# A change to a kernel

A Trainium2 kernel in raw Bass. Each change is traced through the code before it is run; then its result is given, and at the end why.

## The inputs

From the reference program:

~~~python
kernel_name = 'mk_conv_preact_d2_conv_nchw32_f63137'
_drawn_inputs = setup_inputs
def setup_inputs(seed: int = 0):
    np.random.seed(seed)
    _w = jnp.asarray
    def _rec_inputs():
        import jax
        import jax.numpy as jnp
        _gk = jax.random.key(seed)
        x = 7.22e-05 + 1 * jax.random.normal(jax.random.fold_in(_gk, 1), (4, 32, 256, 256), jnp.float32)
        return x
    x = _rec_inputs()
    def _L0_conv_setup():
        import jax, jax.numpy as jnp
        import numpy as np
        PI = np.pi
        EPS_A = 0.0001
        def _frft_1d(x, a):
            a = jnp.clip(a, EPS_A, 2.0 - EPS_A)
            N = x.shape[-1]
            x = jnp.fft.ifftshift(x, axes=-1)
            alpha = a * PI / 2.0
            tan_a2 = jnp.tan(a * PI / 4.0)
            sin_a = jnp.sin(alpha)
            n = jnp.arange(N, dtype=jnp.float32) - N // 2
            c1 = jnp.exp(-1j * PI * n ** 2 * tan_a2 / N)
            c2 = jnp.exp(-1j * PI * n ** 2 / (N * sin_a))
            y = jnp.fft.ifft(jnp.fft.fft(x * c1, axis=-1) * c2, axis=-1)
            y = y * c1 / jnp.sqrt(jnp.abs(sin_a) + 1e-12)
            return jnp.fft.fftshift(y, axes=-1)
        def _frft2d(x, ax, ay):
            y = _frft_1d(x, ay)
            y = jnp.swapaxes(_frft_1d(jnp.swapaxes(y, -1, -2), ax), -1, -2)
            return y
        key = jax.random.key(seed)
        kx, = jax.random.split(key, 1)
        B, C, H, W = (4, 32, 256, 256)
        x = jax.random.normal(kx, (B, C, H, W), dtype=jnp.float32)
        alpha = jnp.float32(0.5)
        w = jnp.zeros((C, 2 * C), dtype=jnp.float32)
        w = w.at[jnp.arange(C), jnp.arange(C)].set(1.0)
        return {'x': x, 'alpha': alpha, 'w': w}
    _L0_conv_all = _L0_conv_setup()
    _L0_conv_in = {k: v for k, v in _L0_conv_all.items() if k in ('alpha', 'w', )}
    del _L0_conv_all
    def _L1_conv_setup():
        import jax, jax.numpy as jnp
        import numpy as np
        key = jax.random.key(seed)
        k1, k2 = jax.random.split(key)
        x = jax.random.normal(k1, (8, 32, 252, 252), dtype=jnp.float32)
        weight = jax.random.normal(k2, (32, 32, 5, 5), dtype=jnp.float32)
        return {'x': x, 'weight': weight}
    _L1_conv_all = _L1_conv_setup()
    _L1_conv_in = {k: v for k, v in _L1_conv_all.items() if k in ('weight', )}
    del _L1_conv_all
    return {
        "x": x,
        "L0_conv_alpha": _L0_conv_in["alpha"],
        "L0_conv_w": _L0_conv_in["w"],
        "L1_conv_weight": _L1_conv_in["weight"],
    }
def setup_inputs(seed=0):
    import zlib
    import numpy as np
    out = dict(_drawn_inputs(seed))
    spreads = {}
    factors = {}
    for name, (base, spread) in spreads.items():
        noise = np.random.default_rng([zlib.crc32(name.encode()), seed]).standard_normal(out[name].shape)
        drawn = base * np.exp(spread * noise) if base else spread * noise
        out[name] = jnp.asarray(drawn.astype(out[name].dtype))
    for name, factor in factors.items():
        out[name] = (out[name] * factor).astype(out[name].dtype)
    return out
~~~

## The kernel

This version passes the check below. Parts that the changes do not touch are left out, as marked.

~~~python
from contextlib import ExitStack
import numpy as np
import concourse.bass as bass
from concourse import mybir
P = 128
F32 = mybir.dt.float32
F16 = mybir.dt.float16
I32 = mybir.dt.int32
ALU = mybir.AluOpType
ACT = mybir.ActivationFunctionType
AX_X = mybir.AxisListType.X
PI = float(np.float32(np.pi))
# ... lines 13 to 15 left out
TWO_PI_A = 6.28125
TWO_PI_B = float(np.float32(2 * np.pi - TWO_PI_A))
TWO_PI_C = float(np.float32(2 * np.pi - TWO_PI_A - np.float64(np.float32(2 * np.pi - TWO_PI_A))))
# ... lines 19 to 24 stand in the diff
    B, C, H, W = x.shape
    Q = P // C
# ... lines 27 to 64 stand in the diff
        quadm = sb("quadm", [P, P])
        ones = sb("ones", [P, P])
        tiny = sb("tiny", [P, 1])
# ... lines 68 to 70 left out
        res = sb("res", [P, 4, 2, W])
# ... lines 72 to 74 left out
        convw_raw = sq[:, :].rearrange("p a b c w -> p (a b c w)")[:, 0:3 * KT * P]\
# ... lines 76 to 82 left out
        outs = sb("outs", [P, 2, 2, W])
        ang_s = sb("ang_s", [P, 3, 3])
        sc = sb("sc", [P, 16])
        bst1 = sb("bst1", [P, C, 6])
        mv1 = sb("mv1", [P, NPAIR, 2])
        gn1 = sb("gn1", [P, 6, NPAIR])
        bst2 = sb("bst2", [P, NBLK, 6])
        gn2 = sb("gn2", [P, 16])
# ... lines 91 to 96 left out
        S = {n: ctx.enter_context(nc.semaphore(n)) for n in names}
        raw_in = [S["raw_in0"], S["raw_in1"]]
        res_in = [S[f"res_in{i}"] for i in range(4)]
        x1_out = [S[f"x1_out{i}"] for i in range(4)]
        st_in = [S["st_in0"], S["st_in1"]]
        first_in = [S["first_in0"], S["first_in1"]]
        cv_out = [S["cv_out0"], S["cv_out1"]]
        x_rows = x.rearrange("b c (k p) w -> b p c k w", p=P)
        x_stat = x.rearrange("b c (p r) w -> b p c (r w)", p=P)
# ... lines 106 to 114 stand in the diff
        class Pair:
            def __init__(self, p, j, c, k):
                self.p, self.j, self.c, self.k = p, j, c, k
        def walk(eng, step, n, start, ahead):
            for u, pair in ((0, Pair(0, 0, 0, 0)), (1, None), (2, Pair(1, 1, 0, 0))):
                start(u)
                step(u, u, pair)
            with eng.Fori(0, 3) as i:
                for q in range(4):
                    step(4 * i + (q + 3), (q + 3) % 4,
                         Pair(4 * i + (q + 2), q % 2, 2 * i + (1 + q // 2), (1 + q // 2) % 2))
            for u in range(15, n + 3):
                ahead(u - 15)
                step(u, u % 4, {HALF - 1: Pair(HALF - 2, 0, HALF // 2 - 1, 1), HALF + 1: Pair(HALF - 1, 1, HALF // 2 - 1, 1)}.get(u))
# ... lines 129 to 143 stand in the diff
                return pair.c + (HALF // 2 * self.h + 1)
            def ended(self, u, pair):
                if not self.conv:
# ... lines 147 to 168 left out
        GCOL = ((0, 0, EW), (3 * EW, 1, OW))
        def gcol_part(j):
            base, first, n = GCOL[j]
            part = parts[:, j, :].rearrange("p (i n) -> p i n", i=2)[:, :, first:first + n]
# ... lines 173 to 178 left out
        block = ctx.enter_context(nc.Block())
        @block.sync
        def _(sp):
# ... lines 182 to 194 left out
            def load_raw(hf, g, k, free=False):
                if not free:
                    wait(sp, "raw_n", hf.pairs + g - 1)
                sp.dma_start(raw[:, k, :, :, :], x_rows[bass.ds(hf.b, 1), :, bass.ds(2 * g, 2), :, :]
                             .rearrange("b p c k w -> (b p) c k w")).then_inc(raw_in[k], 16)
            sp.wait_ge(S["primed"], 1)
            for g in range(C // 4):
                if g >= 2:
                    wait(sp, "st1_done", 4 * (g - 1))
                sp.dma_start(four_channels(g % 2), x_stat[0, :, 4 * g:4 * g + 4, :]).then_inc(first_in[g % 2], 16)
# ... lines 205 to 245 stand in the diff
                load_raw(hf, 0, 0, free=True)
            def ahead(hf, k):
                if hf and k in (1, 2):
                    load_raw(hf, k + 1, k - 1)
            def half(hf):
# ... lines 251 to 255 left out
                        load_raw(hf, 2 * i + (k + 4), k)
                if hf.h == 0 and hf.conv:
                    start_conv(b - 1)
# ... lines 259 to 265 stand in the diff
                    if e is not None:
                        load_chunk(b - 1, e)
                    if hf.stat(u) is not None:
                        load_stats(b + 1, u - 3)
# ... lines 270 to 279 stand in the diff
                            store_out(b - 1, c, k)
                    if isinstance(u, int) and u == 2 and after(hf):
                        pre(after(hf))
                walk(sp, step, hf.n, lambda k: None, lambda k: ahead(after(hf), k))
            def last():
# ... lines 285 to 287 left out
                with sp.Fori(0, HALF // 2 - 1) as i:
                    for e, buf in enumerate((x1t, x1t_more)):
                        load_chunk(B - 1, 2 * i + (e + 2), buf, 2)
                        for k in range(2):
                            store_out(B - 1, 2 * i + e, k)
                for e in (HALF - 2, HALF - 1):
# ... lines 294 to 300 stand in the diff
            batches(sp, half, last)
        @block.gpsimd
        def _(pool):
# ... lines 304 to 307 left out
            nc.gpsimd.memset(Gmid[:, :], 0.0).then_inc(S["setup_p"], 1)
            pool.wait_ge(S["gcol_hi"], 1)
            for j in range(2):
                part, hi, lo = gcol_part(j)
                ins = nc.gpsimd.tensor_tensor(lo, part, hi, ALU.subtract)
            ins.then_inc(S["gcol_lo"], 1)
# ... lines 314 to 332 left out
            def half(hf):
# ... lines 334 to 341 left out
                def step(u, s, pair):
                    if hf.has(u):
                        n = hf.blocks(u)
                        pool.wait_ge(S["sq_done"], hf.first + u + 1)
                        nc.gpsimd.tensor_tensor(sq[:, s % 2, 0, 0:n], sq[:, s % 2, 0, 0:n], sq[:, s % 2, 1, 0:n], ALU.add)\
                            .then_inc(S["sum_done"], 1)
                    if hf.has(u - 1):
                        v, t, m = u - 1, (s + 3) % 4, hf.blocks(u - 1)
                        pool.wait_ge(S["rec_done"], hf.first + v + 1)
                        nc.gpsimd.tensor_tensor(ang[:, t, 0:m], trf[:, t, 0:m, 0, :], sq[:, t % 2, 0, 0:m], ALU.mult)\
                            .then_inc(S["u_done"], 1)
                    if hf.has(u):
                        pool.wait_ge(S["r_done"], hf.first + u + 1)
                        nc.gpsimd.tensor_tensor(sq[:, s % 2, 0, 0:n], sq[:, s % 2, 1, 0:n], mag[:, s, 0:n], ALU.add)\
                            .then_inc(S["d_done"], 1)
                    e = hf.next_chunk(pair, 0)
                    if e is not None:
                        chunk_differences(hf.b - 1, e)
                    e = hf.next_chunk(pair, 1)
                    if e is not None:
                        chunk_lo(hf.b - 1, e, 1 - pair.k)
# ... lines 363 to 377 left out
        def _(act):
            A = nc.scalar
# ... lines 380 to 384 left out
            for j in range(2):
                part, hi, lo = gcol_part(j)
                ins = A.copy(hi, part)
            ins.then_inc(S["gcol_hi"], 1)
            act.wait_ge(S["gcol_lo"], 1)
            for j in range(2):
                _, hi, lo = gcol_part(j)
                for im, to in zip((hi[:, 1, :], lo[:, 1, :]), minus_im(j)):
                    ins = A.activation(to, im, ACT.Copy, scale=-1.0)
# ... lines 394 to 397 left out
            def root_of_variance2(cb):
                act.wait_ge(S["gn2_v"], cb * 4 + 3)
                A.activation(gn2[:, 5:6], gn2[:, 4:5], ACT.Sqrt).then_inc(S["gn2_a"], 1)
            def pair_hi(hf, g, k):
                wait(act, "raw_n", hf.pairs + g + 1)
                A.copy(split[:, k, 0], fold[:, k % 2]).then_inc(S["raw_hi"], 1)
            def normalise(hf, g, k):
                act.wait_ge(S["link1"], (hf.b + 1) * LINKS1)
                act.wait_ge(raw_in[k], (hf.pairs + g) * 8 + (16 - 8 * k))
                A.activation(raw[:, k, 1], raw[:, k, 1], ACT.Identity, bias=gn1[:, 5, bass.ds(g, 1)],
                             scale=gn1[:, 4, bass.ds(g, 1)]).then_inc(S["norm_done"], 1)
            def chunk_hi(cb, e, k, buf=x1t):
                act.wait_ge(S["xc_dif"], cb * HALF + e + 1)
# ... lines 411 to 417 stand in the diff
                if hf and k == 0:
                    normalise(hf, 0, 0)
                    normalise(hf, 1, 1)
                    pair_hi(hf, 0, 0)
                if hf and k == 1:
                    pair_hi(hf, 1, 1)
                if hf and k == 2:
                    normalise(hf, 2, 0)
# ... lines 426 to 433 stand in the diff
                    pair_hi(hf, g + AHEAD, (k + AHEAD) % 4)
                    if not isinstance(g, int) or g + AHEAD + 1 < NPAIR:
                        normalise(hf, g + (AHEAD + 1), (k + AHEAD + 1) % 2)
# ... lines 437 to 466 left out
                def step(u, s, pair):
                    c = hf.ended(u, pair)
                    if c is not None:
                        rows_out(hf.b - 1, c, 1)
                    if hf.has(u):
                        n = hf.blocks(u)
                        act.wait_ge(S["s2_mm"], hf.first + u + 1)
                        k = 2 * (s % 2)
                        A.copy(odd[:, s % 2, 0:n, :], psum[:, k:k + n, 2 * EW:512])
                        A.copy(trf[:, s, 0:n, :, 0:EW:EW - 1], psum[:, k:k + n, 0:2 * EW]
                               .rearrange("p j (i w) -> p j i w", i=2)[:, :, :, 0:EW:EW - 1]).then_inc(S["odd_done"], 1)
                    angle(u, s)
                    e = hf.next_chunk(pair, 1)
                    if e is not None:
                        chunk_hi(hf.b - 1, e, 1 - pair.k)
                    roots(u, s)
                    if pair is not None and hf.conv and pair.j:
                        rows_out(hf.b - 1, pair.c + HALF // 2 * hf.h, 0)
                def start(k):
                    if k == 2 and hf.h == 1 and hf.stats:
                        root_of_variance1(hf.b + 1)
# ... lines 488 to 504 left out
        def _(dve):
            V = nc.vector
            chain = [0]
            def link(ins):
                chain[0] += 1
                ins.then_inc(S["link"], 1)
                dve.wait_ge(S["link"], chain[0])
# ... lines 512 to 539 left out
            link(V.reciprocal(sc[:, 4:5], acc[:, 2:3]))
            link(V.tensor_tensor(sc[:, 5:6], acc[:, 1:2], sc[:, 4:5], ALU.mult))
            link(V.tensor_scalar(sc[:, 6:7], acc[:, 0:1], float(W), None, ALU.mult))
# ... lines 543 to 549 stand in the diff
            link(V.tensor_scalar(th[:, 0:2], th[:, 0:2], sc[:, 5:6], 1.0 / W, ALU.mult, ALU.mult))
            link(V.tensor_scalar(th[:, 4:260], th[:, 4:260], sc[:, 5:6], 1.0 / W, ALU.mult, ALU.mult))
            link(V.tensor_scalar(th[:, 2:4], th[:, 2:4], sc[:, 7:8], None, ALU.mult))
# ... lines 553 to 560 left out
            V.tensor_scalar(kk, kk, -1.0, HALF_PI, ALU.mult, ALU.add).then_inc(S["setup_v"], 1)
# ... lines 562 to 564 left out
            for t in range(2):
                for k in range(2):
                    V.tensor_scalar(kern[:, t, k, 0:256], dft[:, t, k, :], cos_[:, 2 + k:3 + k], None, ALU.mult)
                    ins = V.tensor_scalar(kern[:, t, k, 256:512], dft[:, t, k, :], sc[:, 10 + k:11 + k], None, ALU.mult)
# ... lines 569 to 580 left out
            for j, (t0, t1, ur, ui, gr, gi) in enumerate(work):
                V.tensor_scalar(t0, psum[:, j, 0:256], sc[:, 12 + j // 2:13 + j // 2], None, ALU.mult)
                ins = V.tensor_scalar(t1, psum[:, j, 0:256], sc[:, 14 + j // 2:15 + j // 2], None, ALU.mult)
            link(ins)
            for j, (t0, t1, ur, ui, gr, gi) in enumerate(work):
                V.scalar_tensor_tensor(ur, psum[:, j, 256:512], sc[:, 14 + j // 2:15 + j // 2], t0, ALU.mult, ALU.add)
                ins = V.scalar_tensor_tensor(ui, psum[:, j, 256:512], sc[:, 12 + j // 2:13 + j // 2], t1,
                                             ALU.mult, ALU.subtract)
            link(ins)
            for t0, t1, ur, ui, gr, gi in work:
# ... lines 591 to 593 left out
                ins = V.tensor_tensor(t0, ur, rs, ALU.mult)
            link(ins)
            for t0, t1, ur, ui, gr, gi in work:
                V.tensor_tensor(gr, gr, t1, ALU.add)
                ins = V.tensor_tensor(gi, gi, t0, ALU.subtract)
            ins.then_inc(S["parts_done"], 1)
            dve.wait_ge(S["parts_done"], 1)
# ... lines 601 to 616 stand in the diff
                    dve.wait_ge(st_in[k], (b - 1) * (16 * NPAIR) + 16 * p + 16)
                    V.bn_stats(bst1[:, bass.ds(2 * p + k, 1), :].rearrange("p c s -> p (c s)"), stat_in[:, k, :])\
                        .then_inc(S["st1_done"], 1)
            def link1(ins, b, n):
                ins.then_inc(S["link1"], 1)
                dve.wait_ge(S["link1"], b * LINKS1 + n)
            mean, var, w0, w1 = (gn1[:, n, :] for n in range(4))
            def spread1(b):
                dve.wait_ge(S["st1_done"], (b + 1) * C + PRIME["st1_done"])
                V.memset(gn1[:, 2:4, :], 0.0)
                for g in range(NPAIR):
                    ins = V.bn_aggr(mv1[:, g, :], bst1[:, 2 * g:2 * g + 2, :].rearrange("p c s -> p (c s)"))
                ins.then_inc(S["st1_v"], 1)
            def mean1(b):
# ... lines 631 to 633 left out
                V.tensor_tensor(w0, w0, w0, ALU.mult).then_inc(S["st1_v"], 1)
            def scale1(b):
# ... lines 636 to 641 left out
                link1(V.reciprocal(w0, w1), b, 3)
                link1(V.tensor_tensor(w0, w0, var, ALU.mult), b, 4)
# ... lines 644 to 650 stand in the diff
            mean1(0)
            scale1(0)
            def link2(ins, b, n):
                ins.then_inc(S["link2"], 1)
                dve.wait_ge(S["link2"], b * LINKS2 + n)
            def fold_pair(hf, g, k):
                dve.wait_ge(S["link1"], (hf.b + 1) * LINKS1)
                dve.wait_ge(raw_in[k], (hf.pairs + g) * 8 + (16 - 8 * k))
                V.tensor_scalar(raw[:, k, 0], raw[:, k, 0], gn1[:, 4, bass.ds(g, 1)], gn1[:, 5, bass.ds(g, 1)],
                                ALU.mult, ALU.add).then_inc(S["norm_own"], 1)
                wait(dve, "raw_lo", hf.pairs + g - 1)
# ... lines 662 to 668 left out
                V.tensor_copy(e[:, :, :, 0].rearrange("p f n -> p n f"), a[:, :, 0:P + 1:P]).then_inc(S["raw_n"], 1)
# ... lines 670 to 672 left out
            def normalise_x1(cb, e, buf=x1t, loads=None):
                dve.wait_ge(S["xc_in" if buf is x1t else "xc_more_in"], (cb * HALF + e + 1 if loads is None else loads) * 16)
                V.tensor_scalar(buf[:, 0:CB, 1:1 + W], buf[:, 0:CB, 1:1 + W], gn2[:, 11:12], gn2[:, 12:13],
                                ALU.mult, ALU.add).then_inc(S["xc_pad"], 1)
                dve.wait_ge(S["xc_pad"], cb * HALF + e + 1)
# ... lines 678 to 681 left out
            def add_middle(cb, c):
                dve.wait_ge(S["cv_mm"], cb * (3 * HALF) + 3 * c + 2)
                for k in range(2):
                    wait(dve, "cv_part", cb * NOUT + 2 * c + (k + 1))
                    V.scalar_tensor_tensor(outs[:, k], psum[:, 6, :].rearrange("p (j w) -> p j w", j=2), gn2[:, 9:10],
# ... lines 687 to 699 stand in the diff
                dve.wait_ge(S["gn2_v"], b * 4 + 2)
                V.scalar_tensor_tensor(gn2[:, 4:5], sums2[:, 2:3], EPS, gn2[:, 3:4], ALU.add, ALU.add)\
                    .then_inc(S["gn2_v"], 1)
# ... lines 703 to 727 stand in the diff
                V.tensor_scalar(convw[:, 0], convw_raw[:, :, :, :], gn2[:, 14:15], None, ALU.mult)\
                    .then_inc(S["w_ready"], 1)
                wait(dve, "w_ready", b * 2 + 1)
                V.scalar_tensor_tensor(convw[:, 1], convw_raw[:, :, :, :], gn2[:, 14:15], convw[:, 0],
                                       ALU.mult, ALU.subtract).then_inc(S["w_ready"], 1)
            def half(hf):
# ... lines 734 to 743 stand in the diff
                        product_lo(2 * g + e, (2 * k + e) % 4)
                parts = {1: mean2, 3: var2, 4: scale2, 5: factor2} if hf.h == 0 and hf.conv else {}
# ... lines 746 to 760 left out
                def step(u, s, pair):
                    c = hf.ended(u, pair)
                    if c is not None:
                        add_middle(b - 1, c)
                    if hf.has(u):
                        n, k = hf.blocks(u), 2 * (s % 2)
                        dve.wait_ge(S["odd_done"], hf.first + u + 1)
                        ev = psum[:, k:k + n, 0:2 * EW].rearrange("p j (i w) -> p j i w", i=2)[:, :, :, 1:EW - 1]
                        od = odd[:, s % 2, 0:n, :].rearrange("p j (i w) -> p j i w", i=2)
                        V.tensor_tensor(trf[:, s, 0:n, :, 1:EW - 1], ev, od, ALU.add)
                        V.tensor_tensor(trf[:, s, 0:n, :, W - 1:EW - 1:-1], ev, od, ALU.subtract).then_inc(S["y_free"], 1)
                    if hf.has(u - 1):
                        v, t, m = u - 1, (s + 3) % 4, hf.blocks(u - 1)
                        d = sq[:, t % 2, 0, 0:m]
                        dve.wait_ge(S["d_done"], hf.first + v + 1)
                        V.reciprocal(d, d).then_inc(S["rec_done"], 1)
                    if hf.has(u - 2):
                        v, t, m = u - 2, (s + 2) % 4, hf.blocks(u - 2)
                        dve.wait_ge(S["sgn_done"], hf.first + v + 1)
                        V.scalar_tensor_tensor(ang[:, t, 0:m], ang[:, t, 0:m], float(np.pi / 4), trf[:, t, 0:m, 1, :],
# ... lines 781 to 792 stand in the diff
                        for e in range(m):
                            V.bn_stats(bst2[:, bass.ds(2 * v + (e + 2 * HALF * hf.h), 1), :].rearrange("p c s -> p (c s)"),
                                       res[:, t, e, :]).then_inc(S["st2_done"], 1)
                    if hf.stat(u) is not None:
                        pair_stats(b + 1, u - 3)
                    e = hf.next_chunk(pair, 0)
                    if e is not None:
                        normalise_x1(b - 1, e)
                def start(k):
                    if hf.h == 1 and hf.stats:
                        (spread1, mean1, scale1)[k](b + 1)
# ... lines 804 to 820 left out
        def _(pe):
            T = nc.tensor
            pe.wait_ge(S["g_ready"], 1)
            for j, r, tables in ((0, 0, (0,)), (1, 0, (1,)), (2, 1, (0, 1))):
                terms = [(t, k) for t in tables for k in range(2)]
                for t, k in terms:
                    ins = T.matmul(psum[:, j, :], dft[:, t, k, P * r:P * r + P], kern[:, t, k, :],
                                   start=(t, k) == terms[0], stop=(t, k) == terms[-1])
            ins.then_inc(S["setup_mm"], 1)
            def sum1(b, n):
# ... lines 831 to 834 left out
                else:
                    T.matmul(sums1_sq, ones[:, :], gn1[:, 2, :], start=True, stop=True).then_inc(S["st1_p"], 1)
            def sum2(cb, n):
                pe.wait_ge(S["gn2_v"], cb * 4 + (1, 2, 4)[n])
                to, by, of = ((sums2[:, 0:2], quadm, gn2[:, 0:2]), (sums2[:, 2:3], quadm, gn2[:, 7:8]),
# ... lines 840 to 846 stand in the diff
                wait(pe, "xc_lo", cb * HALF + chunk + 1)
                passes = [(kx, xt, wt) for kx in range(KT) for xt, wt in ((0, 0), (1, 0), (0, 1))]
                cut = len(passes) // 2
                for n, mine in ((0, passes), (1, passes[:cut])) if j == 0 else ((1, passes[cut:]), (2, passes)):
                    if n == 0:
                        wait(pe, "cv_part", cb * NOUT + 2 * chunk - 1)
                    if n == 1 and j == 0:
                        wait(pe, "cv_free", cb * NOUT + 2 * chunk)
                    if n == 2:
                        wait(pe, "cv_part", cb * NOUT + 2 * chunk)
                    blocks = (slice(0, 6, 5), slice(1, 4, 2), slice(2, 5, 2))[n]
                    for kx, xt, wt in mine:
                        ins = T.matmul(psum[:, 5 + n, :], convw[:, wt, (0, 2, 1)[n], kx, :],
                                       conv_in[:, k, xt, blocks, 4 - kx:4 - kx + W],
                                       start=(kx, xt, wt) == passes[0], stop=(kx, xt, wt) == passes[-1])
# ... lines 862 to 869 stand in the diff
                    first = not isinstance(hf.first, int) or hf.first > 0
                    if first and s == 0:
                        wait(pe, "y_free", hf.first)
                    if first and s == 2:
                        pe.wait_ge(S["x1_done"], hf.first)
                    if s >= 2 and hf.conv:
                        wait(pe, "cv_free", (b - 1) * NOUT + HALF * hf.h)
                    if sums is not None:
                        sum2(b - 1, sums)
                    for f in range(2):
# ... lines 880 to 882 left out
                        for kb in range(NB):
                            for xt, gt in ((0, 0), (0, 1), (1, 0)):
                                ins = T.matmul(psum[:, 2 * s + f, :].rearrange("p (i r) -> p i r", i=2)[:, :, 0:R],
# ... lines 886 to 928 left out
                def step(u, s, pair):
                    if isinstance(u, int) and u == 0:
                        wait(pe, "s1_free", hf.chans + C)
                    def part():
                        if pair is not None and hf.conv:
                            conv_part(b - 1, pair.c + HALF // 2 * hf.h, pair.k, pair.j)
                    early = isinstance(u, int) and u in (0, HALF + 1)
                    if early:
                        part()
                    if hf.has(u):
                        transform(u, s, hf.blocks(u))
                    if hf.has(u - 3):
                        mix(u - 3, (s + 1) % 4, hf.blocks(u - 3))
                    if not early:
                        part()
                def start(k):
                    if k and hf.h == 1 and hf.stats:
                        sum1(b + 1, k - 1)
# ... lines 947 to 958 left out
def kernel(**inputs):
# ... lines 960 to 963 left out
    B, C, H, W = x.shape
    Q = P // C
    w0 = np.asarray(inputs["L0_conv_w"])
    w1 = np.asarray(inputs["L1_conv_weight"])
    KT = w1.shape[-1]
# ... lines 969 to 985 stand in the diff
    frq = (n - W // 2).astype(np.float64) ** 2
    grid_sq = np.concatenate([pos.reshape(2, P).T, frq.reshape(2, P).T, np.tile(pos, (P, 1))], axis=1).astype(np.float32)
# ... lines 988 to 996 left out
    args.append(nc.dram_tensor("x1_dram", (B, P, H // Q + 1, W), f32, kind="Internal").ap())
# ... lines 998 to 1000 left out
~~~

## The check

Each version is built for the chip and then run in the instruction-level simulator with its race detector on. The run must end, and the outputs must be finite and agree with the reference within bounds. A version can fail by a data race, a semaphore race, a deadlock, NaN or inf, wrong values, a read of memory that it has not written, or a refusal by the build. The simulator fills memory that was never written with NaN and refuses most reads of bytes that still belong to an earlier tile.

## Change 1, to the kernel above

~~~diff
--- before.py
+++ after.py
@@ -19,6 +19,7 @@
 ROUND = 12582912.0
 X_SCALE = 64.0
 G_SCALE = 4096.0
+ROW_SCALE = 64.0
 W_SCALE = 128.0
 EPS = 1e-5
 def frft_conv_kernel(nc, x, alpha, grid_sq, dft_cos, dft_sin, mix_w, conv_w, tap, quad_mean, out, x1_dram):
@@ -27,38 +28,38 @@
     NPAIR = C // 2
     NB = H // P
     EW, OW = W // 2 + 1, W // 2 - 1
-    NBLK = H // Q + 1
-    NUNIT = NBLK // 2 + 1
+    NBLK = H // Q
+    NUNIT = NBLK // 2
     HALF = NUNIT // 2
-    ROWS = (HALF * 2 * Q, HALF * 2 * Q + Q)
-    RMAX = ROWS[1]
-    EXT = H + 4
+    R = HALF * 2 * Q
     WP = W + 4
     KT = 5
     NOUT = H // Q // 2
     AHEAD = 3
     LINKS1 = 10
-    LINKS2 = 15
+    LINKS2 = 14
+    RES_IN = (10, 8, 8, 8)
+    X1_OUT = (12, 8, 8, 10)
     CB = 5
-    assert P == Q * C and NB == 2 and NBLK == 65 and NUNIT == 33 and NOUT == 2 * HALF
+    assert P == Q * C and NB == 2 and NBLK == 64 and NUNIT == 32 and NOUT == 2 * HALF
     with ExitStack() as ctx:
         def sb(name, shape, dt=F32):
             return ctx.enter_context(nc.sbuf_tensor(name, shape, dt))
         psum = ctx.enter_context(nc.psum_tensor("psum", [P, 8, 512], F32))
-        arena = sb("arena", [P, 8 * RMAX * C // 2])
+        arena = sb("arena", [P, 8 * R * C // 2])
         Zflat = arena[:, :].bitcast(F16).rearrange("p (l n) -> p l n", l=8)
-        Z = arena[:, :].bitcast(F16).rearrange("p (t k r c) -> p t k r c", t=2, k=4, c=C)
+        Z = arena[:, :].bitcast(F16).rearrange("p (t k j c q) -> p t k j c q", t=2, k=4, c=C, q=Q)
         dft = arena[:, 0:1024].rearrange("p (s k m) -> p s k m", s=2, k=2)
         kern = arena[:, 1024:3072].rearrange("p (s k n) -> p s k n", s=2, k=2)
         part_tmp = arena[:, 3072:6144].rearrange("p (i n) -> p i n", n=256)
         parts = arena[:, 6144:7680].rearrange("p (j n) -> p j n", j=3)
         g_sum = arena[:, 7680:8192]
         grid = arena[:, 8192:8712].rearrange("p (i n) -> p i n", i=2)
-        Zmid = sb("Zmid", [P, RMAX * C], F16)
-        Grow = sb("Grow", [P, 2, NB, 2, EXT], F16)
+        Zmid = sb("Zmid", [P, R * C], F16)
+        Grow = sb("Grow", [P, 2, NB, 2, H], F16)
         Gcol = sb("Gcol", [P, 2, 3 * (EW + OW)], F16)
         Gmid = sb("Gmid", [P, 2 * EW], F16)
-        neg_mid = sb("neg_mid", [1, 2, EW], F16)
+        mid = sb("mid", [1, 2, 3, EW], F16)
         mixw = sb("mixw", [P, 2, P])
         convw = sb("convw", [P, 2, 3, KT, P], F16)
         tapm = sb("tapm", [P, 2, P])
@@ -106,9 +107,14 @@
         sums1 = psum[:, 4, 192:192 + 2 * NPAIR]
         sums1_sq = psum[:, 4, 224:224 + NPAIR]
         sums2 = psum[:, 5, 240:244]
-        def rows_of(s, n):
-            return psum[:, 2 * s:2 * s + 2, :].rearrange("p j (i r) -> p (j i) r", i=2)[:, :, 0:n]
-        PRIME = {"raw_n": 2, "raw_lo": 2, "s1_free": 4, "y_free": 2, "cv_free": 2, "cv_part": 2, "cv_out0": 64, "cv_out1": 64,
+        def rows_of(s):
+            return psum[:, 2 * s:2 * s + 2, :].rearrange("p f (i r) -> p (f i) r", i=2)[:, :, 0:R]\
+                .rearrange("p k (j q) -> p k j q", q=Q)
+        def z_rows(t, c):
+            return Z[:, t, :, :, bass.ds(c, 1), :].rearrange("p k j c q -> p k j (c q)")
+        def by_channel(tile):
+            return tile.rearrange("(c q) j w -> c q j w", q=Q)
+        PRIME = {"raw_n": 2, "raw_lo": 2, "s1_free": 4, "y_free": 2, "cv_free": 2, "cv_part": 2, "cv_out0": 16, "cv_out1": 16,
                  "st1_done": 2, "xc_lo": 1, "w_ready": 1, "x1_out0": 16, "x1_out1": 16, "x1_out2": 16, "x1_out3": 16}
         def wait(eng, name, n):
             eng.wait_ge(S[name], n + PRIME.get(name, 0))
@@ -129,15 +135,14 @@
         class Half:
             def __init__(self, b, h, conv, stats):
                 self.b, self.h, self.conv, self.stats = b, h, conv, stats
-                self.n = HALF + h
+                self.n = HALF
                 self.first = b * NUNIT + HALF * h
                 self.pairs = (b * 2 + h) * NPAIR
                 self.chans = (b * 2 + h) * C
-                self.rows = ROWS[h]
             def has(self, v):
                 return not isinstance(v, int) or 0 <= v < self.n
             def blocks(self, v):
-                return 1 if isinstance(v, int) and v == HALF else 2
+                return 2
             def next_chunk(self, pair, j):
                 if pair is None or not self.conv or pair.j != j or (self.h and isinstance(pair.c, int) and pair.c == HALF // 2 - 1):
                     return None
@@ -205,41 +210,62 @@
             sp.wait_ge(S["g_ready"], 2)
             sp.wait_ge(S["setup_p"], 1)
             for r, (t, im) in enumerate(((0, 0), (0, 0), (1, 0), (0, 1), (0, 1), (1, 1))):
-                first = neg_mid[0:1, t, :] if im else Grow[0:1, t, 1, 0, 1:1 + EW]
-                second = Grow[0:1, t, 1, 0 if im else 1, 1:1 + EW]
-                sp.dma_start(Gmid[r:r + 1, 0:EW], first).then_inc(S["mid_in"], 16)
-                sp.dma_start(Gmid[r:r + 1, EW:2 * EW], second).then_inc(S["mid_in"], 16)
+                sp.dma_start(Gmid[r:r + 1, 0:EW], mid[0:1, t, 2 * im, :]).then_inc(S["mid_in"], 16)
+                sp.dma_start(Gmid[r:r + 1, EW:2 * EW], mid[0:1, t, 1 - im, :]).then_inc(S["mid_in"], 16)
+            def is_first(hf, u):
+                return hf.h == 0 and isinstance(u, int) and u == 0
             def load_res(hf, u, s):
                 b, h = hf.b, hf.h
-                per = 9 if s == 0 else 8
-                wait(sp, f"x1_out{s}", b * (16 * per) + 64 * h + 4 * (u - s))
-                for q in range(Q):
-                    row = 8 * u + (q - 1 + 8 * HALF * h)
-                    if isinstance(u, int) and u == 0 and h == 0 and q == 0:
-                        rows = x[bass.ds(b, 1), :, 1:4:2, :]
-                    elif isinstance(u, int) and u == HALF:
-                        r = [H - 1, H - 2, H - 3, 2][q]
-                        rows = x[bass.ds(b, 1), :, r:r + 1, :]
-                    else:
-                        rows = x[bass.ds(b, 1), :, bass.ds(row, 2, step=4), :]
-                    sp.dma_start(res[C * q:C * q + C, s, 0:hf.blocks(u), :], rows.rearrange("b c r w -> (b c) r w"))\
-                      .then_inc(res_in[s], 16)
+                past = 64 * h + 4 * (u - s)
+                if not is_first(hf, u):
+                    past = past + 16 * (X1_OUT[s] - 8) * (s == 0)
+                wait(sp, f"x1_out{s}", b * (16 * X1_OUT[s]) + past)
+                if is_first(hf, u):
+                    tile = by_channel(res[:, s, :, :])
+                    sp.dma_start(tile[:, 0:1, 0, :], x[bass.ds(b, 1), :, H - 1:H, :]
+                                 .rearrange("b c q w -> (b c) q w")).then_inc(res_in[s], 16)
+                    sp.dma_start(tile[:, 1:Q, 0, :], x[bass.ds(b, 1), :, 0:Q - 1, :]
+                                 .rearrange("b c q w -> (b c) q w")).then_inc(res_in[s], 16)
+                    sp.dma_start(tile[:, :, 1, :], x[bass.ds(b, 1), :, Q - 1:2 * Q - 1, :]
+                                 .rearrange("b c q w -> (b c) q w")).then_inc(res_in[s], 16)
+                else:
+                    sp.dma_start(by_channel(res[:, s, :, :]), x[bass.ds(b, 1), :, bass.ds(8 * u + (8 * HALF * h - 1), 2 * Q), :]
+                                 .rearrange("b c (j q) w -> (b c) q j w", q=Q)).then_inc(res_in[s], 16)
+            def store_x1(hf, v, t):
+                b = hf.b
+                sp.wait_ge(S["x1_done"], hf.first + v + 1)
+                if not is_first(hf, v):
+                    sp.dma_start(x1_dram[bass.ds(b, 1), :, bass.ds(2 * v + 2 * HALF * hf.h, 2), :]
+                                 .rearrange("b p j w -> (b p) j w"), res[:, t, :, :]).then_inc(x1_out[t], 16)
+                else:
+                    sp.dma_start(x1_dram[bass.ds(b, 1), :, 1:2, :].rearrange("b p j w -> (b p) j w"), res[:, t, 1:2, :])\
+                        .then_inc(x1_out[t], 16)
+                tile = by_channel(res[:, t, :, :])
+                first, past = (x1_dram[bass.ds(b, 1), :, n:n + 1, :].rearrange("b (c q) j w -> (b c) q (j w)", q=Q)
+                               for n in (0, NBLK))
+                if is_first(hf, v):
+                    sp.dma_start(first[:, 1:Q, :], tile[:, 1:Q, 0, :]).then_inc(x1_out[t], 16)
+                    sp.dma_start(first[:, 0:1, :], tile[:, 2:3, 0, :]).then_inc(x1_out[t], 16)
+                    sp.dma_start(past[:, 0:1, :], tile[:, 0:1, 0, :]).then_inc(x1_out[t], 16)
+                    sp.dma_start(past[:, 3:4, :], tile[:, 3:4, 0, :]).then_inc(x1_out[t], 16)
+                if hf.h == 1 and isinstance(v, int) and v == HALF - 1:
+                    sp.dma_start(past[:, 1:2, :], tile[:, 3:4, 1, :]).then_inc(x1_out[t], 16)
+                    sp.dma_start(past[:, 2:3, :], tile[:, 2:3, 1, :]).then_inc(x1_out[t], 16)
             def load_chunk(cb, e, buf=x1t, ring=1):
                 wait(sp, "xc_lo", cb * HALF + e + (1 - ring))
                 sp.dma_start(buf[:, 0:CB, 1:1 + W], x1_dram[bass.ds(cb, 1), :, bass.ds(4 * e, CB), :]
                              .rearrange("b p j w -> (b p) j w")).then_inc(S["xc_in" if buf is x1t else "xc_more_in"], 16)
             def store_out(cb, c, k):
                 wait(sp, "cv_free", cb * NOUT + 2 * c + (k + 1))
-                for q in range(Q):
-                    sp.dma_start(out[bass.ds(cb, 1), :, bass.ds(16 * c + (4 * k + q), 2, step=8), :]
-                                 .rearrange("b c r w -> (b c) r w"), outs[C * q:C * q + C, k, :, :])\
-                      .then_inc(cv_out[k], 16)
+                sp.dma_start(out[bass.ds(cb, 1), :, bass.ds(16 * c, 16), :]
+                             .rearrange("b c (j k q) w -> (b c) q k j w", j=2, q=Q)[:, :, k, :, :], by_channel(outs[:, k, :, :]))\
+                    .then_inc(cv_out[k], 16)
             def load_weights(cb):
                 sp.wait_ge(S["u_done"], (cb + 1) * NUNIT)
                 sp.dma_start(convw_raw[:, 0:2], conv_w).then_inc(S["w_in"], 16)
             def start_conv(cb):
                 for s in range(4):
-                    wait(sp, f"x1_out{s}", (cb + 1) * (16 * (9 if s == 0 else 8)))
+                    wait(sp, f"x1_out{s}", (cb + 1) * (16 * X1_OUT[s]))
                 load_chunk(cb, 0)
             def pre(hf):
                 load_raw(hf, 1, 1)
@@ -259,7 +285,7 @@
                 load_res(hf, 0, 0)
                 sp.wait_ge(S["s1_free"], hf.chans + C + 4)
                 for r, (t, ri) in enumerate(((0, 0), (1, 0), (0, 0), (0, 1), (1, 1), (0, 1))):
-                    sp.dma_start(Zmid[r:r + 1, 0:hf.rows * C], Zflat[0:1, 4 * t + 2 + ri, 0:hf.rows * C])\
+                    sp.dma_start(Zmid[r:r + 1, :], Zflat[0:1, 4 * t + 2 + ri, :])\
                       .then_inc(S["zmid_in"], 16)
                 def step(u, s, pair):
                     e = hf.next_chunk(pair, 0)
@@ -270,10 +296,7 @@
                     if hf.has(u - 1) and not (isinstance(u, int) and u == 1):
                         load_res(hf, u - 1, (s + 3) % 4)
                     if hf.has(u - 3):
-                        v, t, m = u - 3, (s + 1) % 4, hf.blocks(u - 3)
-                        sp.wait_ge(S["x1_done"], hf.first + v + 1)
-                        sp.dma_start(x1_dram[bass.ds(b, 1), :, bass.ds(2 * v + 2 * HALF * hf.h, m), :]
-                                     .rearrange("b p j w -> (b p) j w"), res[:, t, 0:m, :]).then_inc(x1_out[t], 16)
+                        store_x1(hf, u - 3, (s + 1) % 4)
                     c = hf.ended(u, pair)
                     if c is not None:
                         for k in range(2):
@@ -294,7 +317,7 @@
                     for k in range(2):
                         store_out(B - 1, e, k)
                 for k in range(2):
-                    wait(sp, f"cv_out{k}", B * HALF * 64)
+                    wait(sp, f"cv_out{k}", B * HALF * 16)
             pre(Half(0, 0, False, True))
             for k in range(4):
                 ahead(Half(0, 0, False, True), k)
@@ -411,7 +434,7 @@
                 A.copy(conv_in[:, k, 0], buf[:, :, :]).then_inc(S["xc_hi"], 1)
             def rows_out(cb, c, k):
                 act.wait_ge(S["cv_mm"], cb * (3 * HALF) + 3 * c + (2 * k + 1))
-                wait(act, f"cv_out{k}", cb * (HALF * 64) + c * 64)
+                wait(act, f"cv_out{k}", cb * (HALF * 16) + c * 16)
                 A.activation(outs[:, k, :, :], psum[:, 5 + 2 * k, :].rearrange("p (j w) -> p j w", j=2),
                              ACT.Identity, bias=gn2[:, 8:9], scale=gn2[:, 9:10]).then_inc(S["cv_part"], 1)
             def ahead(hf, k):
@@ -426,8 +449,7 @@
             def half(hf):
                 def product_hi(c, s):
                     act.wait_ge(S["s1_mm"], hf.chans + c + 1)
-                    A.activation(Z[:, 0, :, 0:hf.rows, bass.ds(c, 1)].rearrange("p k r c -> p k (r c)"),
-                                 rows_of(s, hf.rows), ACT.Copy, scale=1.0 / G_SCALE).then_inc(S["z_hi"], 1)
+                    A.activation(z_rows(0, c), rows_of(s), ACT.Copy).then_inc(S["z_hi"], 1)
                 def pair(g, k):
                     for e in range(2):
                         product_hi(2 * g + e, (2 * k + e) % 4)
@@ -543,7 +565,7 @@
             link(V.reciprocal(sc[:, 7:8], sc[:, 6:7]))
             link(V.tensor_scalar(sc[:, 8:9], acc[:, 0:1], 1e-12, None, ALU.add))
             link(V.reciprocal(sc[:, 9:10], sc[:, 8:9]))
-            link(V.tensor_scalar(mixw[:, 0, :], mixw[:, 0, :], sc[:, 9:10], 1.0 / (X_SCALE * G_SCALE), ALU.mult, ALU.mult))
+            link(V.tensor_scalar(mixw[:, 0, :], mixw[:, 0, :], sc[:, 9:10], 1.0 / (ROW_SCALE * G_SCALE), ALU.mult, ALU.mult))
             link(V.tensor_scalar(mixw[:, 1, :], mixw[:, 1, :], -2.0 / float(np.pi), None, ALU.mult))
             th, kk = grid[:, 0, :], grid[:, 1, :]
             link(V.tensor_scalar(th, th, PI, None, ALU.mult))
@@ -601,16 +623,17 @@
             link(V.tensor_tensor(g_sum, parts[:, 0, :], parts[:, 1, :], ALU.add))
             rows = [full.rearrange("p (i n) -> p i n", i=2) for full in (g_sum, parts[:, 2, :])]
             for j in range(2):
-                ins = V.tensor_copy(Grow[:, 0, j, :, 1:1 + H], rows[j])
+                V.tensor_scalar(Grow[:, 0, j, :, 1:H], rows[j][:, :, 0:H - 1], ROW_SCALE / G_SCALE, None, ALU.mult)
+                V.tensor_scalar(Grow[:, 0, j, :, 0:1], rows[j][:, :, H - 1:H], ROW_SCALE / G_SCALE, None, ALU.mult)
+            link(V.tensor_copy(mid[0:1, 0, 0:2, :], rows[1][0:1, :, 0:EW]))
+            V.tensor_tensor(mid[0:1, 1, 0:2, :], rows[1][0:1, :, 0:EW], mid[0:1, 0, 0:2, :], ALU.subtract)
+            for j in range(2):
+                V.scalar_tensor_tensor(Grow[:, 1, j, :, 1:H], rows[j][:, :, 0:H - 1], ROW_SCALE / G_SCALE,
+                                       Grow[:, 0, j, :, 1:H], ALU.mult, ALU.subtract)
+                ins = V.scalar_tensor_tensor(Grow[:, 1, j, :, 0:1], rows[j][:, :, H - 1:H], ROW_SCALE / G_SCALE,
+                                             Grow[:, 0, j, :, 0:1], ALU.mult, ALU.subtract)
             link(ins)
-            for j in range(2):
-                ins = V.tensor_tensor(Grow[:, 1, j, :, 1:1 + H], rows[j], Grow[:, 0, j, :, 1:1 + H], ALU.subtract)
-            link(ins)
-            for to, of in ((0, 2), (H + 1, H - 1), (H + 2, H - 2), (H + 3, 3)):
-                for t in range(2):
-                    V.tensor_copy(Grow[:, t, :, :, to:to + 1], Grow[:, t, :, :, of:of + 1])
-            V.tensor_scalar(neg_mid[0:1, :, :], Grow[0:1, :, 1, 1, 1:1 + EW], -1.0, None, ALU.mult)\
-                .then_inc(S["g_ready"], 1)
+            V.tensor_scalar(mid[0:1, :, 2, :], mid[0:1, :, 1, :], -1.0, None, ALU.mult).then_inc(S["g_ready"], 1)
             first_stats(range(3, C // 4))
             def pair_stats(b, p):
                 for k in range(2):
@@ -644,7 +667,7 @@
                 link1(V.tensor_tensor(w0, w0, w1, ALU.add), b, 5)
                 link1(V.tensor_scalar(w0, w0, 0.5, None, ALU.mult), b, 6)
                 link1(V.reciprocal(w0, w0), b, 7)
-                link1(V.tensor_scalar(gn1[:, 4, :], w0, X_SCALE, None, ALU.mult), b, 8)
+                link1(V.tensor_copy(gn1[:, 4, :], w0), b, 8)
                 link1(V.tensor_tensor(w0, mean, gn1[:, 4, :], ALU.mult), b, 9)
                 V.tensor_scalar(gn1[:, 5, :], w0, -1.0, None, ALU.mult).then_inc(S["link1"], 1)
             spread1(0)
@@ -687,13 +710,12 @@
                                            outs[:, k], ALU.mult, ALU.add).then_inc(S["cv_free"], 1)
             def spread2(b):
                 dve.wait_ge(S["st2_done"], (b + 1) * NBLK)
-                link2(V.tensor_copy(bst2[0:C, 0, :], bst2[0:C, NBLK - 1, :]), b, 1)
                 V.memset(gn2[:, 4:8], 0.0)
-                V.bn_aggr(gn2[:, 0:2], bst2[:, 0:NBLK - 1, :].rearrange("p j s -> p (j s)")).then_inc(S["gn2_v"], 1)
+                V.bn_aggr(gn2[:, 0:2], bst2[:, :, :].rearrange("p j s -> p (j s)")).then_inc(S["gn2_v"], 1)
             def mean2(b):
                 dve.wait_ge(S["gn2_p"], b * 3 + 1)
-                link2(V.tensor_copy(gn2[:, 2:4], sums2[:, 0:2]), b, 2)
-                link2(V.tensor_tensor(gn2[:, 6:7], gn2[:, 0:1], gn2[:, 2:3], ALU.subtract), b, 3)
+                link2(V.tensor_copy(gn2[:, 2:4], sums2[:, 0:2]), b, 1)
+                link2(V.tensor_tensor(gn2[:, 6:7], gn2[:, 0:1], gn2[:, 2:3], ALU.subtract), b, 2)
                 V.tensor_tensor(gn2[:, 7:8], gn2[:, 6:7], gn2[:, 6:7], ALU.mult).then_inc(S["gn2_v"], 1)
             def var2(b):
                 dve.wait_ge(S["gn2_p"], b * 3 + 2)
@@ -703,25 +725,25 @@
             def scale2(b):
                 dve.wait_ge(S["gn2_a"], b + 1)
                 dve.wait_ge(S["gn2_v"], b * 4 + 3)
-                link2(V.reciprocal(gn2[:, 6:7], gn2[:, 5:6]), b, 4)
-                link2(V.tensor_tensor(gn2[:, 6:7], gn2[:, 6:7], gn2[:, 4:5], ALU.mult), b, 5)
-                link2(V.tensor_tensor(gn2[:, 6:7], gn2[:, 6:7], gn2[:, 5:6], ALU.add), b, 6)
-                link2(V.tensor_scalar(gn2[:, 10:11], gn2[:, 6:7], 0.5, None, ALU.mult), b, 7)
+                link2(V.reciprocal(gn2[:, 6:7], gn2[:, 5:6]), b, 3)
+                link2(V.tensor_tensor(gn2[:, 6:7], gn2[:, 6:7], gn2[:, 4:5], ALU.mult), b, 4)
+                link2(V.tensor_tensor(gn2[:, 6:7], gn2[:, 6:7], gn2[:, 5:6], ALU.add), b, 5)
+                link2(V.tensor_scalar(gn2[:, 10:11], gn2[:, 6:7], 0.5, None, ALU.mult), b, 6)
                 V.tensor_tensor(wmax[:, 1:2], wmax[:, 0:1], gn2[:, 10:11], ALU.add).then_inc(S["gn2_v"], 1)
-                link2(V.reciprocal(gn2[:, 7:8], gn2[:, 10:11]), b, 8)
-                link2(V.tensor_scalar(gn2[:, 11:12], gn2[:, 7:8], X_SCALE, None, ALU.mult), b, 9)
-                link2(V.scalar_tensor_tensor(gn2[:, 12:13], gn2[:, 2:3], -1.0, gn2[:, 11:12], ALU.mult, ALU.mult), b, 10)
+                link2(V.reciprocal(gn2[:, 7:8], gn2[:, 10:11]), b, 7)
+                link2(V.tensor_scalar(gn2[:, 11:12], gn2[:, 7:8], X_SCALE, None, ALU.mult), b, 8)
+                link2(V.scalar_tensor_tensor(gn2[:, 12:13], gn2[:, 2:3], -1.0, gn2[:, 11:12], ALU.mult, ALU.mult), b, 9)
                 dve.wait_ge(S["w_in"], (b + 2) * 16)
                 V.scalar_tensor_tensor(convw_raw[:, 0:2, 3, :], tapm[:, :, :], gn2[:, 10:11], convw_raw[:, 0:2, 3, :],
                                        ALU.mult, ALU.add).then_inc(S["link2"], 1)
             def factor2(b):
                 dve.wait_ge(S["gn2_p"], b * 3 + 3)
                 link2(V.tensor_scalar(gn2[:, 13:14].bitcast(I32), sums2[:, 3:4].bitcast(I32), 0x7F800000, None,
-                                      ALU.bitwise_and), b, 12)
+                                      ALU.bitwise_and), b, 11)
                 V.tensor_copy(gn2[:, 8:9], gn2[:, 2:3])
                 V.tensor_scalar(gn2[:, 9:10], gn2[:, 13:14], 1.0 / (W_SCALE * X_SCALE), None, ALU.mult)
-                link2(V.reciprocal(gn2[:, 14:15], gn2[:, 13:14]), b, 13)
-                link2(V.tensor_tensor(convw_raw[:, 2], convw_raw[:, 0], convw_raw[:, 1], ALU.add), b, 14)
+                link2(V.reciprocal(gn2[:, 14:15], gn2[:, 13:14]), b, 12)
+                link2(V.tensor_tensor(convw_raw[:, 2], convw_raw[:, 0], convw_raw[:, 1], ALU.add), b, 13)
                 V.tensor_scalar(gn2[:, 14:15], gn2[:, 14:15], W_SCALE, None, ALU.mult).then_inc(S["link2"], 1)
             def weights(b):
                 dve.wait_ge(S["link2"], (b + 1) * LINKS2)
@@ -734,10 +756,7 @@
                 b = hf.b
                 def product_lo(c, s):
                     dve.wait_ge(S["z_hi"], hf.chans + c + 1)
-                    V.scalar_tensor_tensor(Z[:, 1, :, 0:hf.rows, bass.ds(c, 1)].rearrange("p k r c -> p k (r c)"),
-                                           rows_of(s, hf.rows), 1.0 / G_SCALE,
-                                           Z[:, 0, :, 0:hf.rows, bass.ds(c, 1)].rearrange("p k r c -> p k (r c)"),
-                                           ALU.mult, ALU.subtract).then_inc(S["s1_free"], 1)
+                    V.tensor_tensor(z_rows(1, c), rows_of(s), z_rows(0, c), ALU.subtract).then_inc(S["s1_free"], 1)
                 def pair(g, k):
                     fold_pair(hf, g + AHEAD, (k + AHEAD) % 2)
                     for e in range(2):
@@ -781,12 +800,12 @@
                                                ALU.subtract, ALU.mult).then_inc(S["ang_done"], 1)
                     if hf.has(u - 3):
                         v, t, m = u - 3, (s + 1) % 4, hf.blocks(u - 3)
-                        per = 9 if t == 0 else 8
                         dve.wait_ge(S["mix_mm"], hf.first + v + 1)
+                        more = 64 * hf.h + 16 * (RES_IN[t] - 8)
                         if isinstance(v, int):
-                            dve.wait_ge(res_in[t], b * (64 * per) + 256 * hf.h + 64 * (v // 4 + 1))
+                            dve.wait_ge(res_in[t], b * (16 * RES_IN[t]) + 16 * (v // 4 + 1) + more)
                         else:
-                            dve.wait_ge(res_in[t], b * (64 * per) + 256 * hf.h + 16 * v + (64 - 16 * t))
+                            dve.wait_ge(res_in[t], b * (16 * RES_IN[t]) + 4 * v + (16 - 4 * t + more))
                         V.tensor_tensor(res[:, t, 0:m, :], psum[:, 4, 0:256 * m].rearrange("p (j w) -> p j w", j=m),
                                         res[:, t, 0:m, :], ALU.add).then_inc(S["x1_done"], 1)
                         dve.wait_ge(S["x1_done"], hf.first + v + 1)
@@ -840,7 +859,7 @@
                               (sums2[:, 3:4], ones, wmax[:, 1:2]))[n]
                 T.matmul(to, by[:, :], of, start=True, stop=True).then_inc(S["gn2_p"], 1)
             def sum2_read(cb, n):
-                name, value = (("link2", cb * LINKS2 + 2), ("gn2_v", cb * 4 + 3), ("link2", cb * LINKS2 + 12))[n]
+                name, value = (("link2", cb * LINKS2 + 1), ("gn2_v", cb * 4 + 3), ("link2", cb * LINKS2 + 11))[n]
                 pe.wait_ge(S[name], value)
             def conv_part(cb, chunk, k, j):
                 wait(pe, "w_ready", cb * 2 + 2)
@@ -862,8 +881,7 @@
                     if n != 1 or j == 1:
                         ins.then_inc(S["cv_mm"], 1)
             def half(hf):
-                b, R = hf.b, hf.rows
-                first_row = ROWS[0] * hf.h
+                b, first_row = hf.b, R * hf.h
                 def channel(c, k, e, sums=None):
                     s = (2 * k + e) % 4
                     wait(pe, "s1_free", hf.chans + c - 3)
@@ -969,17 +987,17 @@
     mix_w = np.zeros((P, 2, P), w0.dtype)
     for q in range(Q):
         for part in range(2):
-            mix_w[q * C:(q + 1) * C, part, q * C:(q + 1) * C] = w0[:, part * C:(part + 1) * C].T
+            mix_w[q::Q, part, q::Q] = w0[:, part * C:(part + 1) * C].T
     conv_w = np.zeros((P, 2, KT, P), w1.dtype)
     tap = np.zeros((P, 2, P), np.float32)
     for q in range(Q):
         for ky in range(KT):
             kb, qi = divmod(q + 4 - ky, Q)
             for kx in range(KT):
-                conv_w[qi * C:(qi + 1) * C, kb, kx, q * C:(q + 1) * C] = w1[:, :, ky, kx].T
+                conv_w[qi::Q, kb, kx, q::Q] = w1[:, :, ky, kx].T
         kb, qi = divmod(q + 1, Q)
-        tap[qi * C:(qi + 1) * C, kb, q * C:(q + 1) * C] = np.eye(C, dtype=np.float32)
-    group = (np.arange(P) % C) // 2
+        tap[qi::Q, kb, q::Q] = np.eye(C, dtype=np.float32)
+    group = np.arange(P) // (2 * Q)
     quad_mean = ((group[:, None] == group[None, :]) / (2.0 * Q)).astype(np.float32)
     n = np.arange(W)
     pos = np.minimum(n, W - n).astype(np.float64) ** 2
~~~

### Trace

1. Diff, in order.
- Constants: ROW_SCALE = 64; NBLK 65→64, NUNIT 33→32, R = 128, LINKS2 15→14; new tables RES_IN and X1_OUT. Arena, Z, Zmid and Grow shrink; `mid` replaces `neg_mid`.
- Helpers: `rows_of`, `z_rows`, `by_channel`; cv_out primes 64→16.
- Half: n = HALF; blocks always 2.
- SP: Gmid loads from `mid`; `load_res`, new `store_x1` and `store_out` use a (c q) partition order; waits on x1_out and cv_out change; Zmid loads take the full width.
- ACT: rows_out wait, product_hi scale.
- DVE: mixw scale, Grow shift and scale, gn1[:,4], spread2, link2 numbers, product_lo, res_in wait.
- PE: link2 numbers in sum2_read, first_row.
- Host: mix_w, conv_w, tap and group in the new partition order.

2. Sizes. HALF = 16, R = 16·2·4 = 128. The arena is 8·128·32/2 = 16384 floats; the last setup alias, grid, ends at 8712. Zflat has n = 32768/8 = 4096 fp16 per plane, equal to Zmid's R·C. All shrink except `mid`, 6·129·2 = 1548 bytes per partition, while `neg_mid` (516) leaves. The arena alone gives back 2048 bytes, so no space question arises.

3. Row order. Does Grow position m still mean row m−1? `Grow[:, 0, j, :, 1:H]` takes `rows[j][:, :, 0:H - 1]`, and position 0 takes row 255. With `first_row = R * hf.h`, half 0 covers positions 0..127 and half 1 covers 128..255. Block n holds rows 4n−1..4n+2, block 0 holding 255, 0, 1, 2. `load_res` for u = 0 loads exactly that: q=0 from row H−1, q=1..3 from rows 0..2, block 1 from rows 3..6. The residual agrees.

4. Setup hazards. mid[0:1,0,0:2] is written under `link`, then subtracted against; its low half and the Grow low parts precede `link(ins)`; the negation follows that wait and carries g_ready. SP waits `g_ready` ≥ 2 before reading `mid`. Gmid's first and second operands for im = 0 are mid 0 and 1, for im = 1 mid 2 and 0, as before. The writers exist under those names.

5. Scaling. Old: raw×64, Grow×4096, product×1/4096. New: raw×1, Grow×64, product×1. Both leave 64·x·g in Z, and mixw divides by ROW_SCALE·G_SCALE. They agree.

6. link2 count. mean2 gives 1, 2; scale2 gives 3 to 9 plus one unwaited (10); factor2 gives 11, 12, 13 plus one (14). LINKS2 = 14. sum2_read's 1 and 11 name the copies out of sums2. st2_done gets 2·16·2 = 64 per batch, equal to NBLK. These close.

7. res_in[0]. The first unit makes three DMAs, 48. DVE at v = 0, t = 0 in batch 0: 4·0 + 16 − 0 + 16·2 = 48. At v = 4: 64. At v = 12 (an int): 16·4 + 32 = 96, against 48 + 3·16 = 96. Half 1 adds 64. Total 160 = 16·RES_IN[0].

8. Next, x1_out[0]. X1_OUT[0] = 12 presumes that the first unit's store makes five DMAs (one of block 1 plus four for the edge rows), then 3 in half 0 and 4 in half 1. Does that store ever take its special branch? The condition is `return hf.h == 0 and isinstance(u, int) and u == 0`. `store_x1(hf, u - 3, (s + 1) % 4)` reaches v = 0 when u = 3. In `walk`, only u = 0, 1, 2 are Python integers at the start; u = 3 comes from
`with eng.Fori(0, 3) as i:` ... `step(4 * i + (q + 3), (q + 3) % 4,`
with q = 0. There u is an expression in the loop register, and v = u − 3 is one as well. The `isinstance` test is false, so `is_first` is false when the code is emitted, whatever value i has at run time. The code separates the two cases itself: `has` begins `not isinstance(v, int) or`.

9. Consequence in the emitted loop body: v at q = 0 takes the generic DMA only, one increment of 16 on x1_out[0]. No other visible call of `store_x1` has v = 0. The second special case, `v == HALF - 1`, occurs at u = 18, in the Python range(15, 19), so it is an int and works: x1_out[3] does reach 10. Only the first-unit case is lost.

10. Who waits for the missing four? `load_res` for u = 4, s = 0 in batch 0: past = 0 + 4·(4 − 0) = 16, and as `is_first` is false, `16 * (X1_OUT[s] - 8) * (s == 0)` adds 64, giving 80. `wait` adds the prime 16: the threshold is 96.

SP by hand, batch 0, half 0: load_res(0,0) early; u = 2 loads unit 1 (slot 1); u = 3 loads unit 2 and stores v = 0 (slot 0, +16); u = 4 loads unit 3 and stores v = 1 (slot 1); u = 5 calls load_res with u − 1 = 4 and slot (1+3)%4 = 0. This is i = 0, q = 2, so it is inside the loop.

At that point x1_out[0] can be at most 16 (prime) + 16 = 32. The next increment on it is the store of v = 4 at u = 7, behind the blocked wait on the same SP instruction stream. 32 never becomes 96.

11. Could anything else raise x1_out[0]? The visible increments are the `.then_inc(x1_out[t], 16)` lines of `store_x1`, all issued by SP. The prime is stated as 16 in PRIME, and the priming lines are left out, but the first-trip arithmetic of the old version used the same 16. DVE, with v = 4 needing res_in[0] ≥ 64 while only 48 arrived, then stops as well, and the other engines run dry behind it.

12. Other places. Had the branch run, the edge rows would be right: block 0 q=0 from row 1 (tile q=2), block 64 from 255, 254, 253, 2. Chunk 15 reads blocks 60..64, within x1_dram's 65. cv_out now gets one DMA per store, matching the factor 16 and prime 16. The host arrays with `q::Q` match p = 4c + q, and group = p//8 pairs channels.

13. A separate fault of address. `by_channel` splits the SBUF partition dim into (c q), so dim 1 steps whole partitions. The Trainium skill's page "DMA: Bandwidth & Descriptors" says that such an access pattern builds and runs but puts the data in the wrong bytes, since the partition comes from dim 0 alone. `load_res` and `store_out` both use it. If modelled, that means wrong data; whether this builder refuses it is not shown. Either way it does not remove the wait of step 10.

14. Weighing. The wait for 96 against a ceiling of 32 holds on every schedule, in the first batch, before any output is stored. Misplaced residual data would be a separate fault, and a refusal of the partition split is merely possible. The forecast is that SP stalls at its load of unit 4 and the run hangs.

Verdict before the run: it deadlocks (chance of passing: 3 in 100).

### Result

The version was refused by the build.

~~~text
AssertionError: Cannot rearrange SBTensorHandle or PSumTensorHandle across different partitions
  line 163, in batch: half(Half(b, 0, conv, stats))
  line 285, in half: load_res(hf, 0, 0)
  line 224, in load_res: tile = by_channel(res[:, s, :, :])
  line 116, in by_channel: return tile.rearrange("(c q) j w -> c q j w", q=Q)
~~~

## Why change 1 failed

Another version passed the same check. Against the failing version (the hunks that bear on the fault; 3 others are left out):

~~~diff
--- before.py
+++ after.py
@@ -38,8 +38,8 @@
     AHEAD = 3
     LINKS1 = 10
     LINKS2 = 14
-    RES_IN = (10, 8, 8, 8)
-    X1_OUT = (12, 8, 8, 10)
+    RES_IN = (19, 16, 16, 16)
+    X1_OUT = (14, 8, 8, 10)
     CB = 5
     assert P == Q * C and NB == 2 and NBLK == 64 and NUNIT == 32 and NOUT == 2 * HALF
     with ExitStack() as ctx:
@@ -112,9 +112,7 @@
                 .rearrange("p k (j q) -> p k j q", q=Q)
         def z_rows(t, c):
             return Z[:, t, :, :, bass.ds(c, 1), :].rearrange("p k j c q -> p k j (c q)")
-        def by_channel(tile):
-            return tile.rearrange("(c q) j w -> c q j w", q=Q)
-        PRIME = {"raw_n": 2, "raw_lo": 2, "s1_free": 4, "y_free": 2, "cv_free": 2, "cv_part": 2, "cv_out0": 16, "cv_out1": 16,
+        PRIME = {"raw_n": 2, "raw_lo": 2, "s1_free": 4, "y_free": 2, "cv_free": 2, "cv_part": 2, "cv_out0": 32, "cv_out1": 32,
                  "st1_done": 2, "xc_lo": 1, "w_ready": 1, "x1_out0": 16, "x1_out1": 16, "x1_out2": 16, "x1_out3": 16}
         def wait(eng, name, n):
             eng.wait_ge(S[name], n + PRIME.get(name, 0))
@@ -122,10 +120,13 @@
             def __init__(self, p, j, c, k):
                 self.p, self.j, self.c, self.k = p, j, c, k
         def walk(eng, step, n, start, ahead):
-            for u, pair in ((0, Pair(0, 0, 0, 0)), (1, None), (2, Pair(1, 1, 0, 0))):
-                start(u)
+            for u, pair in ((0, Pair(0, 0, 0, 0)), (1, None), (2, Pair(1, 1, 0, 0)), (3, Pair(2, 0, 1, 1))):
+                if u < 3:
+                    start(u)
                 step(u, u, pair)
-            with eng.Fori(0, 3) as i:
+            for u in range(4, 7):
+                step(u, u % 4, Pair(u - 1, (u - 1) % 2, (u - 1) // 2, (u - 1) // 2 % 2))
+            with eng.Fori(1, 3) as i:
                 for q in range(4):
                     step(4 * i + (q + 3), (q + 3) % 4,
                          Pair(4 * i + (q + 2), q % 2, 2 * i + (1 + q // 2), (1 + q // 2) % 2))
@@ -221,16 +222,16 @@
                     past = past + 16 * (X1_OUT[s] - 8) * (s == 0)
                 wait(sp, f"x1_out{s}", b * (16 * X1_OUT[s]) + past)
                 if is_first(hf, u):
-                    tile = by_channel(res[:, s, :, :])
-                    sp.dma_start(tile[:, 0:1, 0, :], x[bass.ds(b, 1), :, H - 1:H, :]
-                                 .rearrange("b c q w -> (b c) q w")).then_inc(res_in[s], 16)
-                    sp.dma_start(tile[:, 1:Q, 0, :], x[bass.ds(b, 1), :, 0:Q - 1, :]
-                                 .rearrange("b c q w -> (b c) q w")).then_inc(res_in[s], 16)
-                    sp.dma_start(tile[:, :, 1, :], x[bass.ds(b, 1), :, Q - 1:2 * Q - 1, :]
-                                 .rearrange("b c q w -> (b c) q w")).then_inc(res_in[s], 16)
+                    for q in range(Q):
+                        n = (q - 1) % H
+                        sp.dma_start(res[q::Q, s, 0, :], x[bass.ds(b, 1), :, n:n + 1, :].rearrange("b c r w -> (b c) (r w)"))\
+                            .then_inc(res_in[s], 16)
+                    sp.dma_start(res[:, s, 1, :], x[bass.ds(b, 1), :, Q - 1:2 * Q - 1, :].rearrange("b c q w -> (b c) q w"))\
+                        .then_inc(res_in[s], 16)
                 else:
-                    sp.dma_start(by_channel(res[:, s, :, :]), x[bass.ds(b, 1), :, bass.ds(8 * u + (8 * HALF * h - 1), 2 * Q), :]
-                                 .rearrange("b c (j q) w -> (b c) q j w", q=Q)).then_inc(res_in[s], 16)
+                    for j in range(2):
+                        sp.dma_start(res[:, s, j, :], x[bass.ds(b, 1), :, bass.ds(8 * u + (8 * HALF * h + Q * j - 1), Q), :]
+                                     .rearrange("b c q w -> (b c) q w")).then_inc(res_in[s], 16)
             def store_x1(hf, v, t):
                 b = hf.b
                 sp.wait_ge(S["x1_done"], hf.first + v + 1)
@@ -240,26 +241,27 @@
                 else:
                     sp.dma_start(x1_dram[bass.ds(b, 1), :, 1:2, :].rearrange("b p j w -> (b p) j w"), res[:, t, 1:2, :])\
                         .then_inc(x1_out[t], 16)
-                tile = by_channel(res[:, t, :, :])
-                first, past = (x1_dram[bass.ds(b, 1), :, n:n + 1, :].rearrange("b (c q) j w -> (b c) q (j w)", q=Q)
-                               for n in (0, NBLK))
+                def row(block, q, j, of):
+                    sp.dma_start(x1_dram[bass.ds(b, 1), q::Q, block:block + 1, :].rearrange("b c j w -> (b c) (j w)"),
+                                 res[of::Q, t, j, :]).then_inc(x1_out[t], 16)
                 if is_first(hf, v):
-                    sp.dma_start(first[:, 1:Q, :], tile[:, 1:Q, 0, :]).then_inc(x1_out[t], 16)
-                    sp.dma_start(first[:, 0:1, :], tile[:, 2:3, 0, :]).then_inc(x1_out[t], 16)
-                    sp.dma_start(past[:, 0:1, :], tile[:, 0:1, 0, :]).then_inc(x1_out[t], 16)
-                    sp.dma_start(past[:, 3:4, :], tile[:, 3:4, 0, :]).then_inc(x1_out[t], 16)
+                    for q in range(1, Q):
+                        row(0, q, 0, q)
+                    row(0, 0, 0, 2)
+                    row(NBLK, 0, 0, 0)
+                    row(NBLK, 3, 0, 3)
                 if hf.h == 1 and isinstance(v, int) and v == HALF - 1:
-                    sp.dma_start(past[:, 1:2, :], tile[:, 3:4, 1, :]).then_inc(x1_out[t], 16)
-                    sp.dma_start(past[:, 2:3, :], tile[:, 2:3, 1, :]).then_inc(x1_out[t], 16)
+                    row(NBLK, 1, 1, 3)
+                    row(NBLK, 2, 1, 2)
             def load_chunk(cb, e, buf=x1t, ring=1):
                 wait(sp, "xc_lo", cb * HALF + e + (1 - ring))
                 sp.dma_start(buf[:, 0:CB, 1:1 + W], x1_dram[bass.ds(cb, 1), :, bass.ds(4 * e, CB), :]
                              .rearrange("b p j w -> (b p) j w")).then_inc(S["xc_in" if buf is x1t else "xc_more_in"], 16)
             def store_out(cb, c, k):
                 wait(sp, "cv_free", cb * NOUT + 2 * c + (k + 1))
-                sp.dma_start(out[bass.ds(cb, 1), :, bass.ds(16 * c, 16), :]
-                             .rearrange("b c (j k q) w -> (b c) q k j w", j=2, q=Q)[:, :, k, :, :], by_channel(outs[:, k, :, :]))\
-                    .then_inc(cv_out[k], 16)
+                for j in range(2):
+                    sp.dma_start(out[bass.ds(cb, 1), :, bass.ds(16 * c + (8 * j + 4 * k), Q), :]
+                                 .rearrange("b c q w -> (b c) q w"), outs[:, k, j, :]).then_inc(cv_out[k], 16)
             def load_weights(cb):
                 sp.wait_ge(S["u_done"], (cb + 1) * NUNIT)
                 sp.dma_start(convw_raw[:, 0:2], conv_w).then_inc(S["w_in"], 16)
~~~

The refusal comes from a helper that splits the partition dimension of an SBUF tensor in two:

`return tile.rearrange("(c q) j w -> c q j w", q=Q)`

Applied to `res[:, s, :, :]`, it would give c 32 entries stepping four partitions, and q, a second dimension, four entries stepping one. The builder does not allow a rearrange across partitions of an SBUF handle. The first call met is `tile = by_channel(res[:, s, :, :])` in `load_res(hf, 0, 0)`, where `is_first` is true, so the assertion stops the build there. The generic load, `store_x1` and `store_out` call it too.

The rule that decides is the message's. The DMA page lists the same pattern, later dimensions stepping whole partitions, but says it builds and runs; here the builder refuses it earlier, so the two differ on that point.

The repair deletes `by_channel`. The edge rows use `res[q::Q, s, 0, :]` and `res[of::Q, t, j, :]`, which step partitions in dim 0 only. Whole blocks use `res[:, s, j, :]` or `outs[:, k, j, :]`, with the channel and row split left on the DRAM side. This cures the fault. `RES_IN[0]` becomes 19 (5 + 7·2) and `cv_out` counts 32 per store, to match the added DMAs.

The trace in hindsight. Step 13 found the pattern and quoted the right page, but left the builder's answer open, and step 14 then ranked it last: "a refusal of the partition split is merely possible". What was assumed is that the rearrange yields a view. That a refusal outranks a hang needs no run: `load_res(hf, 0, 0)` is traced while the program is built, so any refusal there comes before any semaphore is waited on. Step 13's closing sentence, "Either way it does not remove the wait of step 10", is therefore false for the case of a refusal: no program is left to reach that wait. The replaced lines hinted at it, taking `res[C * q:C * q + C, s, ...]` one quarter at a time. The exact assertion text could not be read from the kernel.

The hang of steps 8 to 10 was not run. Its arithmetic holds on a recount: threshold 16 + 64 + 16 = 96 against at most 32. The passing version does not have it: `walk` now unrolls u = 3 to 6 as Python integers and loops with `eng.Fori(1, 3)`, so `is_first(hf, 0)` is true when the store is emitted, and `X1_OUT[0]` is 14.

To carry over. When a change puts channel and row together in the partition order, check every rearrange of a raw Bass SBUF tensor (an `SBTensorHandle`) that splits its partition dimension: this builder refuses it. Rank such a build refusal before any fault that needs a run.
